# A change to a kernel

A Trainium2 kernel in Tile for eight cores. Each change is traced through the code before it is run; then its result is given, and at the end why.

## The reference

~~~python
import numpy as np
import jax
import jax.numpy as jnp
def _softmax(x, axis=-1):
    return jax.nn.softmax(x, axis=axis)
def _gelu(x):
    return jax.nn.gelu(x, approximate=True)
def _silu(x):
    return jax.nn.silu(x)
def _sigmoid(x):
    return jax.nn.sigmoid(x)
def _layernorm(x, axis=-1, eps=1e-05):
    m = jnp.mean(x, axis=axis, keepdims=True)
    v = jnp.var(x, axis=axis, keepdims=True)
    return (x - m) / jnp.sqrt(v + eps)
def _scatter_add(tgt, idx, src, axis=0):
    return tgt.at[idx].add(src)
def _segment_sum(src, seg, n):
    return jax.ops.segment_sum(src, seg, n)
kernel_name = 'mk_adj_resnorm_d2_adj_r2_3860de'
def setup_float32(seed: int=0):
    np.random.seed(seed)
    _w = jnp.asarray
    def _rec_inputs():
        import jax
        import jax.numpy as jnp
        _gk = jax.random.key(0)
        x = -0.000125 + 0.9999 * jax.random.normal(jax.random.fold_in(_gk, 1), (64, 128, 128), jnp.float32)
        _w = (1.0 + jnp.arange(128, dtype=jnp.float32)) ** (-0.5)
        _w = _w / _w.mean()
        _pij = jnp.clip(0.015625 * _w[:, None] * _w[None, :], 0.0, 1.0)
        _a = jax.random.uniform(jax.random.fold_in(_gk, 2), (128, 128)) < _pij
        _a = jnp.logical_or(_a, jnp.swapaxes(_a, -1, -2))
        _a = jnp.logical_or(_a, jnp.eye(128, dtype=bool))
        _af = _a.astype(jnp.float32)
        _af = _af * jax.random.uniform(jax.random.fold_in(_gk, 3), (128, 128), jnp.float32, 0.05, 0.000488281)
        adj = _af
        return (x, adj)
    x, adj = _rec_inputs()
    def _L0_gnn_setup():
        import jax, jax.numpy as jnp
        import numpy as np
        B, T, D, H = (64, 1024, 128, 128)
        MAX_SKIP = 4
        def _lstm_last(Wih, Whh, bih, bhh, xs):
            N, _, Hd = xs.shape
            bias = bih + bhh
            def step(carry, x_t):
                h, c = carry
                g = x_t @ Wih.T + h @ Whh.T + bias
                i, f, gg, o = jnp.split(g, 4, axis=-1)
                c = jax.nn.sigmoid(f) * c + jax.nn.sigmoid(i) * jnp.tanh(gg)
                h = jax.nn.sigmoid(o) * jnp.tanh(c)
                return ((h, c), None)
            init = (jnp.zeros((N, Hd), xs.dtype), jnp.zeros((N, Hd), xs.dtype))
            (h_last, _), _ = jax.lax.scan(step, init, jnp.swapaxes(xs, 0, 1))
            return h_last
        key = jax.random.key(0)
        ks = jax.random.split(key, 8)
        s = 0.05
        x = jax.random.normal(ks[0], (B, T, D), jnp.float32)
        adj = jax.random.uniform(ks[1], (T, T), jnp.float32) / T
        Wg0 = jax.random.normal(ks[2], (D, H), jnp.float32) * s
        bg0 = jnp.zeros((H,), jnp.float32)
        Wg1 = jax.random.normal(ks[3], (H, H), jnp.float32) * s
        bg1 = jnp.zeros((H,), jnp.float32)
        Wih = jax.random.normal(ks[4], (MAX_SKIP, 4 * H, H), jnp.float32) * s
        Whh = jax.random.normal(ks[5], (MAX_SKIP, 4 * H, H), jnp.float32) * s
        bih = jax.random.normal(ks[6], (MAX_SKIP, 4 * H), jnp.float32) * s
        bhh = jax.random.normal(ks[7], (MAX_SKIP, 4 * H), jnp.float32) * s
        return dict(x=x, adj=adj, Wg0=Wg0, bg0=bg0, Wg1=Wg1, bg1=bg1, Wih=Wih, Whh=Whh, bih=bih, bhh=bhh)
    _L0_gnn_all = _L0_gnn_setup()
    _L0_gnn_in = {k: v for k, v in _L0_gnn_all.items() if k in ('Wg0', 'bg0', 'Wg1', 'bg1', 'Wih', 'Whh', 'bih', 'bhh')}
    del _L0_gnn_all
    def _L1_gnn_setup():
        import jax, jax.numpy as jnp
        import numpy as np
        B, N, IN_DIM, OUT_DIM, H = (2, 2048, 128, 128, 4)
        HEAD_DIM = OUT_DIM // H
        EDGE_P = 0.01
        key = jax.random.key(0)
        k1, k2, k3 = jax.random.split(key, 3)
        h = jax.random.normal(k1, (B, N, IN_DIM), dtype=jnp.float32)
        W = jax.random.normal(k2, (IN_DIM, 3 * OUT_DIM), dtype=jnp.float32) / np.sqrt(IN_DIM)
        adj = (jax.random.uniform(k3, (N, N)) < EDGE_P).astype(jnp.float32)
        adj = jnp.maximum(adj, jnp.eye(N, dtype=jnp.float32))
        return {'h': h, 'W': W, 'adj': adj}
    _L1_gnn_all = _L1_gnn_setup()
    _L1_gnn_in = {k: v for k, v in _L1_gnn_all.items() if k in ('W',)}
    del _L1_gnn_all
    return {'x': x, 'adj': adj, 'L0_gnn_Wg0': _L0_gnn_in['Wg0'], 'L0_gnn_bg0': _L0_gnn_in['bg0'], 'L0_gnn_Wg1': _L0_gnn_in['Wg1'], 'L0_gnn_bg1': _L0_gnn_in['bg1'], 'L0_gnn_Wih': _L0_gnn_in['Wih'], 'L0_gnn_Whh': _L0_gnn_in['Whh'], 'L0_gnn_bih': _L0_gnn_in['bih'], 'L0_gnn_bhh': _L0_gnn_in['bhh'], 'L1_gnn_W': _L1_gnn_in['W']}
def reference_float32(x, adj, L0_gnn_Wg0, L0_gnn_bg0, L0_gnn_Wg1, L0_gnn_bg1, L0_gnn_Wih, L0_gnn_Whh, L0_gnn_bih, L0_gnn_bhh, L1_gnn_W):
    import jax
    import jax.numpy as jnp
    def _L0_gnn_ref(x, adj, Wg0, bg0, Wg1, bg1, Wih, Whh, bih, bhh):
        import jax, jax.numpy as jnp
        import numpy as np
        B, T, D, H = (64, 1024, 128, 128)
        MAX_SKIP = 4
        def _lstm_last(Wih, Whh, bih, bhh, xs):
            N, _, Hd = xs.shape
            bias = bih + bhh
            def step(carry, x_t):
                h, c = carry
                g = x_t @ Wih.T + h @ Whh.T + bias
                i, f, gg, o = jnp.split(g, 4, axis=-1)
                c = jax.nn.sigmoid(f) * c + jax.nn.sigmoid(i) * jnp.tanh(gg)
                h = jax.nn.sigmoid(o) * jnp.tanh(c)
                return ((h, c), None)
            init = (jnp.zeros((N, Hd), xs.dtype), jnp.zeros((N, Hd), xs.dtype))
            (h_last, _), _ = jax.lax.scan(step, init, jnp.swapaxes(xs, 0, 1))
            return h_last
        h = jax.nn.relu(jnp.einsum('ts,bsh->bth', adj, x @ Wg0 + bg0))
        h = jax.nn.relu(jnp.einsum('ts,bsh->bth', adj, h @ Wg1 + bg1))
        Bv, Tv, Hd = h.shape
        for p in range(1, MAX_SKIP + 1):
            nw = Tv // p
            wins = h[:, :nw * p, :].reshape(Bv * nw, p, Hd)
            last = _lstm_last(Wih[p - 1], Whh[p - 1], bih[p - 1], bhh[p - 1], wins)
            idx = jnp.arange(nw) * p + (p - 1)
            h = h.at[:, idx, :].set(last.reshape(Bv, nw, Hd))
        return h
    def _L1_gnn_ref(h, W, adj):
        import jax, jax.numpy as jnp
        import numpy as np
        B, N, IN_DIM, OUT_DIM, H = (2, 2048, 128, 128, 4)
        HEAD_DIM = OUT_DIM // H
        EDGE_P = 0.01
        Bn, Nn, _ = h.shape
        qkv = h @ W
        qkv = qkv.reshape(Bn, Nn, 3, H, HEAD_DIM).transpose(2, 0, 3, 1, 4)
        q, k, v = (qkv[0], qkv[1], qkv[2])
        mask = jnp.where(adj == 0, -jnp.inf, 0.0)
        scores = jnp.einsum('bhid,bhjd->bhij', q, k) / np.sqrt(HEAD_DIM) + mask
        attn = jax.nn.softmax(scores, axis=-1)
        out = jnp.einsum('bhij,bhjd->bhid', attn, v)
        return out.transpose(0, 2, 1, 3).reshape(Bn, Nn, OUT_DIM)
    x = _layernorm(x + _L0_gnn_ref(x, adj, L0_gnn_Wg0, L0_gnn_bg0, L0_gnn_Wg1, L0_gnn_bg1, L0_gnn_Wih, L0_gnn_Whh, L0_gnn_bih, L0_gnn_bhh), axis=-1)
    x = _layernorm(x + _L1_gnn_ref(x, L1_gnn_W, adj), axis=-1)
    return x
_drawn_inputs = setup_float32
def setup_float32(seed=0):
    import zlib
    import numpy as np
    out = dict(_drawn_inputs(seed))
    spreads = {'L0_gnn_bg0': (0.0, 0.8), 'L0_gnn_bg1': (0.0, 0.8)}
    factors = {'L0_gnn_Wg0': 8.0, 'L0_gnn_Wg1': 8.0, 'L0_gnn_Wih': 8.0, 'L0_gnn_Whh': 8.0}
    for name, (base, spread) in spreads.items():
        noise = np.random.default_rng([zlib.crc32(name.encode()), seed]).standard_normal(out[name].shape)
        drawn = base * np.exp(spread * noise) if base else spread * noise
        out[name] = jnp.asarray(drawn.astype(out[name].dtype))
    for name, factor in factors.items():
        out[name] = (out[name] * factor).astype(out[name].dtype)
    return out
def setup_inputs():
    return {k: jnp.asarray(v).astype(jnp.bfloat16) for k, v in setup_float32(0).items()}
def reference(**inputs):
    out = reference_float32(**{k: v.astype(jnp.float32) for k, v in inputs.items()})
    return jax.tree.map(lambda v: v.astype(jnp.bfloat16), out)
~~~

## The kernel

This version passes the check below.

~~~python
import numpy as np
from contextlib import ExitStack
import concourse.bass as bass
import concourse.tile as tile
from concourse import mybir
from concourse.libnrt import PhysicalAddress, get_dma_mask_from_physical, logical_to_physical_core_id
BF = mybir.dt.bfloat16
F32 = mybir.dt.float32
ACT = mybir.ActivationFunctionType
ALU = mybir.AluOpType
AX = mybir.AxisListType
NB = 8
GB = 2
NG = NB // GB
EPS = 1e-5
NEG = -1.0e30
NAT = (1, 0, 3, 2)
def input_shard_spec():
    return {"x": (("core_a", "core_b", "hbm"), None, None)}
def _targets(arm):
    r = arm.logical % 8
    dst_phys = logical_to_physical_core_id(arm.logical - r, arm.node_id_4)
    return r, dst_phys
def kernel(tc, ins, outs):
    nc = tc.nc
    x, adj = ins["x"], ins["adj"]
    Wih, Whh = ins["L0_gnn_Wih"], ins["L0_gnn_Whh"]
    bih, bhh = ins["L0_gnn_bih"], ins["L0_gnn_bhh"]
    W = ins["L1_gnn_W"]
    out = outs[0]
    es = ExitStack()
    with es:
        cst = es.enter_context(tc.tile_pool(name="cst", bufs=1))
        wk = es.enter_context(tc.tile_pool(name="wk", bufs=3))
        psL = es.enter_context(tc.tile_pool(name="psL", bufs=1, space=bass.MemoryType.PSUM))
        psM = es.enter_context(tc.tile_pool(name="psM", bufs=4, space=bass.MemoryType.PSUM))
        def mps(name, dt=F32):
            return psM.tile([128, 512 if dt == F32 else 1024], dt, name=name, tag="misc")
        adj_s = cst.tile([128, 128], BF, name="adj_s")
        nc.sync.dma_start(adj_s[:], adj[:, :])
        xn = [cst.tile([128, GB, 128], BF, name=f"xn{g}") for g in range(NG)]
        for g in range(NG):
            nc.sync.dma_start(xn[g][:], x[g * GB:(g + 1) * GB].rearrange("b t d -> t b d"))
        wg = cst.tile([128, 2, 128], BF, name="wg")
        nc.scalar.dma_start(wg[:, 0, :], ins["L0_gnn_Wg0"][:, :])
        nc.scalar.dma_start(wg[:, 1, :], ins["L0_gnn_Wg1"][:, :])
        bgb = cst.tile([128, 2, 128], BF, name="bgb")
        nc.scalar.dma_start(bgb[:, 0, :], ins["L0_gnn_bg0"][:].partition_broadcast(128))
        nc.scalar.dma_start(bgb[:, 1, :], ins["L0_gnn_bg1"][:].partition_broadcast(128))
        biasT = cst.tile([128, 4, 128], BF, name="biasT")
        nc.vector.memset(biasT[:], 0.0)
        nc.sync.dma_start(biasT[0:4], bih[:, :].rearrange("p (g h) -> g p h", g=4))
        nc.sync.dma_start(biasT[4:8], bhh[:, :].rearrange("p (g h) -> g p h", g=4))
        wihn = [cst.tile([128, 4, 128], BF, name=f"wihn{p}") for p in range(4)]
        whhn = [cst.tile([128, 4, 128], BF, name=f"whhn{p}") for p in range(4)]
        for p in range(4):
            nc.sync.dma_start(wihn[p][:], Wih[p].rearrange("(g r) d -> r g d", g=4))
            if p:
                nc.sync.dma_start(whhn[p][:], Whh[p].rearrange("(g r) d -> r g d", g=4))
        wn = cst.tile([128, 384], BF, name="wn")
        nc.sync.dma_start(wn[:], W[:, :])
        ident = cst.tile([128, 128], BF, name="ident")
        nc.gpsimd.memset(ident[:], 0.0)
        nc.gpsimd.affine_select(out=ident[:], in_=ident[:], compare_op=ALU.not_equal, fill=1.0, base=0,
                                pattern=[[-1, 128]], channel_multiplier=1)
        nident = cst.tile([128, 128], BF, name="nident")
        nc.vector.tensor_scalar(nident[:], ident[:], -1.0, None, op0=ALU.mult)
        sel = cst.tile([128, 4], BF, name="sel")
        for j in range(4):
            nc.vector.tensor_add(sel[:, j:j + 1], ident[:, NAT[j]:NAT[j] + 1], ident[:, NAT[j] + 4:NAT[j] + 5])
        hmask = cst.tile([128, 4], BF, name="hmask")
        nc.vector.tensor_reduce(hmask[:], ident[:].rearrange("p (h e) -> p h e", h=4), axis=AX.X, op=ALU.max)
        mh = cst.tile([128, 2], F32, name="mh")
        nc.vector.memset(mh[:], -0.5)
        mTz = [cst.tile([128, 128], BF, name=f"mTz{g}") for g in range(NG)]
        vaug = [cst.tile([128, GB, 4, 33], BF, name=f"vaug{g}") for g in range(NG)]
        for g in range(NG):
            nc.gpsimd.memset(mTz[g][:], 0.0)
            nc.gpsimd.memset(vaug[g][:, :, :, 32:33], 1.0)
        gath = [cst.tile([128, 8, GB * 128], BF, name=f"gath{g}") for g in range(NG)]
        for g in range(NG):
            nc.gpsimd.memset(gath[g][:], 0.0)
        adjT = cst.tile([128, 128], BF, name="adjT")
        pt = mps("padj", BF)
        nc.tensor.transpose(pt[:, :128], adj_s[:], ident[:])
        nc.vector.tensor_copy(adjT[:], pt[:, :128])
        mb = cst.tile([128, 128], BF, name="mb")
        nc.vector.tensor_scalar(mb[:], adj_s[:], 0.0, NEG, op0=ALU.is_equal, op1=ALU.mult)
        mbT = cst.tile([128, 128], BF, name="mbT")
        nc.vector.tensor_scalar(mbT[:], adjT[:], 0.0, NEG, op0=ALU.is_equal, op1=ALU.mult)
        wT = [cst.tile([128, 8, 128], BF, name=f"wT{p}") for p in range(4)]
        def prep_w(p):
            pw = mps(f"pw{p}", BF)
            nblk = 8 if p else 4
            for j in range(4):
                nc.tensor.transpose(pw[:, j * 128:(j + 1) * 128], wihn[p][:, NAT[j], :], ident[:])
                if p:
                    nc.tensor.transpose(pw[:, (4 + j) * 128:(5 + j) * 128], whhn[p][:, NAT[j], :], ident[:])
            nc.vector.tensor_copy(wT[p][:, :nblk, :], pw[:, :nblk * 128].rearrange("q (a b) -> q a b", b=128))
        hT = [cst.tile([128, GB, 128], BF, name=f"hT{g}") for g in range(NG)]
        GW = GB * 128
        def gcn(g):
            adjB = adjT[:].unsqueeze(1).broadcast_to([128, GB, 128])
            z = mps(f"z{g}")
            for b in range(GB):
                nc.tensor.matmul(z[:, b * 128:(b + 1) * 128], lhsT=xn[g][:, b, :], rhs=adjT[:], start=True, stop=True)
            zT = wk.tile([128, GW], BF, name="zT")
            nc.vector.tensor_copy(zT[:], z[:, :GW])
            h1 = mps(f"h1{g}")
            nc.tensor.matmul(h1[:, :GW], lhsT=wg[:, 0, :], rhs=zT[:], start=True, stop=False)
            nc.tensor.matmul(h1[:, :GW].rearrange("q (b t) -> q b t", b=GB), lhsT=bgb[:, 0, :], rhs=adjB, start=False, stop=True)
            h1T = wk.tile([128, GW], BF, name="h1T")
            nc.scalar.activation(h1T[:], h1[:, :GW], ACT.Relu)
            u2 = mps(f"u2{g}")
            for b in range(GB):
                nc.tensor.matmul(u2[:, b * 128:(b + 1) * 128], lhsT=h1T[:, b * 128:(b + 1) * 128], rhs=wg[:, 1, :], start=True, stop=True)
            u2n = wk.tile([128, GW], BF, name="u2n")
            nc.vector.tensor_copy(u2n[:], u2[:, :GW])
            h2 = mps(f"h2{g}")
            nc.tensor.matmul(h2[:, :GW].rearrange("q (b t) -> q b t", b=GB), lhsT=bgb[:, 1, :], rhs=adjB, start=True, stop=False, skip_group_check=True)
            for b in range(GB):
                nc.tensor.matmul(h2[:, b * 128:(b + 1) * 128], lhsT=u2n[:, b * 128:(b + 1) * 128], rhs=adjT[:], start=False, stop=True, skip_group_check=True)
            nc.scalar.activation(hT[g][:].rearrange("q b t -> q (b t)"), h2[:, :GW], ACT.Relu)
        last_act = [None]
        def lstm_level(g, p):
            nw = 128 // p
            N = GB * nw
            h = hT[g]
            def xs(t):
                return h[:, :, 0:nw * p].rearrange("q b (k p) -> q b k p", p=p)[:, :, :, t]
            def seg(ap):
                return ap.rearrange("q (b k) -> q b k", b=GB)
            hprev = None
            A = wk.tile([128, 5 * N], BF, name=f"A{g}", tag=f"A{g}", bufs=2)
            for t in range(p):
                first, lastt = t == 0, t == p - 1
                lo = 1 if first else 0
                ps = psL.tile([128, 512], F32, name=f"ps{g}_{p}_{t}", tag=f"gate{g}")
                if p == 1:
                    ps2 = mps(f"psg{g}")
                    spans = [(ps, [1, 2]), (ps2, [3])]
                else:
                    spans = [(ps, list(range(lo, 4)))]
                where = {}
                for tl, gates in spans:
                    n = len(gates)
                    nc.tensor.matmul(tl[:, :n * N].rearrange("q (a n) -> q a n", a=n), lhsT=biasT[:, p - 1, :],
                                     rhs=sel[:, gates[0]:gates[0] + n].unsqueeze(2).broadcast_to([128, n, N]),
                                     start=True, stop=False, skip_group_check=True)
                    for k, j in enumerate(gates):
                        dst = tl[:, k * N:(k + 1) * N]
                        where[j] = (tl, k)
                        nc.tensor.matmul(seg(dst), lhsT=wT[p - 1][:, j, :], rhs=xs(t), start=False, stop=first, skip_group_check=True)
                if not first:
                    for j in range(4):
                        tl, k = where[j]
                        nc.tensor.matmul(tl[:, k * N:(k + 1) * N], lhsT=wT[p - 1][:, 4 + j, :], rhs=hprev[:], start=False, stop=True, skip_group_check=True)
                tl, k = where[lo]
                nc.scalar.activation(A[:, lo * N:3 * N], tl[:, k * N:(k + 3 - lo) * N], ACT.Sigmoid)
                tl, k = where[3]
                nc.scalar.activation(A[:, 4 * N:], tl[:, k * N:(k + 1) * N], ACT.Tanh)
                if lastt:
                    ctile = wk.tile([128, N], BF, name=f"C{g}", tag=f"C{g}", bufs=2)
                    C = ctile[:]
                else:
                    An = wk.tile([128, 5 * N], BF, name=f"A{g}", tag=f"A{g}", bufs=2)
                    C = An[:, 3 * N:4 * N]
                if first:
                    nc.vector.tensor_mul(C, A[:, N:2 * N], A[:, 4 * N:])
                else:
                    P = wk.tile([128, 2 * N], BF, name=f"P{g}", tag=f"P{g}", bufs=2)
                    nc.vector.tensor_mul(P[:], A[:, 0:2 * N], A[:, 3 * N:])
                    nc.vector.tensor_add(C, P[:, :N], P[:, N:])
                T = wk.tile([128, N], BF, name=f"T{g}", tag=f"T{g}", bufs=2)
                last_act[0] = nc.scalar.activation(T[:], C, ACT.Tanh)
                if lastt:
                    nc.vector.tensor_mul(xs(p - 1), seg(A[:, 2 * N:3 * N]), seg(T[:]))
                else:
                    hprev = wk.tile([128, N], BF, name=f"H{g}", tag=f"H{g}", bufs=2)
                    nc.vector.tensor_mul(hprev[:], A[:, 2 * N:3 * N], T[:])
                    A = An
        def stats(src, g, nm):
            st = wk.tile([128, GB, 6], F32, name=f"st{nm}")
            mv = wk.tile([128, GB, 2], F32, name=f"mv{nm}")
            for b in range(GB):
                nc.vector.bn_stats(st[:, b, :], src(b))
                nc.vector.bn_aggr(mv[:, b, :], st[:, b, :])
            ve = wk.tile([128, GB], F32, name=f"ve{nm}")
            rs = wk.tile([128, GB], F32, name=f"rs{nm}")
            nc.gpsimd.tensor_scalar(ve[:], mv[:, :, 1], EPS, None, op0=ALU.add)
            nc.gpsimd.tensor_tensor(rs[:], ve[:], mh[:, :GB], op=ALU.pow)
            return mv, rs
        wqT = cst.tile([128, 2, 128], BF, name="wqT")
        wqz = cst.tile([128, 4, 128], BF, name="wqz")
        Mh = cst.tile([128, 4, 128], BF, name="Mh")
        def prep_qk():
            pq = mps("pq", BF)
            nc.tensor.transpose(pq[:, 0:128], wn[:, 0:128], ident[:])
            nc.tensor.transpose(pq[:, 128:256], wn[:, 128:256], ident[:])
            nc.vector.tensor_copy(wqT[:].rearrange("q a b -> q (a b)"), pq[:, :256])
            nc.vector.tensor_mul(wqz[:], wqT[:, 0, :].unsqueeze(1).broadcast_to([128, 4, 128]),
                                 hmask[:].unsqueeze(2).broadcast_to([128, 4, 128]))
            pm = mps("pm")
            for h in range(4):
                nc.tensor.matmul(pm[:, h * 128:(h + 1) * 128], lhsT=wqz[:, h, :], rhs=wqT[:, 1, :], start=True, stop=True)
            nc.vector.tensor_copy(Mh[:].rearrange("q a b -> q (a b)"), pm[:])
        x1 = [cst.tile([128, GB, 128], BF, name=f"x1{g}") for g in range(NG)]
        x1T = [cst.tile([128, GB, 128], BF, name=f"x1T{g}") for g in range(NG)]
        Gt = [cst.tile([128, 4, GB, 128], BF, name=f"Gt{g}") for g in range(NG)]
        def pre_attn(g):
            xh = mps(f"xh{g}")
            xv = xh[:, :GW].rearrange("q (b d) -> q b d", b=GB)
            nc.tensor.matmul(xv, lhsT=ident[:], rhs=xn[g][:], start=True, stop=False, skip_group_check=True)
            for b in range(GB):
                nc.tensor.matmul(xv[:, b, :], lhsT=hT[g][:, b, :], rhs=ident[:], start=False, stop=True, skip_group_check=True)
            mv, rs = stats(lambda b: xv[:, b, :], g, "a")
            for b in range(GB):
                nc.vector.tensor_scalar(x1[g][:, b, :], xv[:, b, :], mv[:, b, 0:1], rs[:, b:b + 1], op0=ALU.subtract, op1=ALU.mult)
            pt = mps(f"pt{g}", BF)
            for b in range(GB):
                nc.tensor.transpose(pt[:, b * 128:(b + 1) * 128], x1[g][:, b, :], ident[:])
            nc.vector.tensor_copy(x1T[g][:].rearrange("q a b -> q (a b)"), pt[:, :GW])
            for hh in range(2):
                gp = mps(f"gp{g}{hh}")
                for k in range(2):
                    nc.tensor.matmul(gp[:, k * GW:(k + 1) * GW], lhsT=Mh[:, hh * 2 + k, :], rhs=x1T[g][:].rearrange("q a b -> q (a b)"), start=True, stop=True)
                nc.vector.tensor_copy(Gt[g][:, hh * 2:hh * 2 + 2].rearrange("q a b c -> q (a b c)"), gp[:])
            vp = mps(f"vp{g}")
            for b in range(GB):
                nc.tensor.matmul(vp[:, b * 128:(b + 1) * 128], lhsT=x1T[g][:, b, :], rhs=wn[:, 256:384], start=True, stop=True)
            nc.scalar.copy(vaug[g][:, :, :, 0:32], vp[:, :GW].rearrange("q (b h e) -> q b h e", b=GB, h=4))
            m8 = wk.tile([128, GB * 4], BF, name="m8")
            for b in range(GB):
                sp = mps(f"sp{g}{b}")
                nc.tensor.matmul(sp[:].rearrange("q (h j) -> q h j", h=4), lhsT=ident[:], rhs=mb[:].unsqueeze(1).broadcast_to([128, 4, 128]),
                                 start=True, stop=False, skip_group_check=True)
                for h in range(4):
                    nc.tensor.matmul(sp[:, h * 128:(h + 1) * 128], lhsT=Gt[g][:, h, b, :], rhs=x1T[g][:, b, :], start=False, stop=True, skip_group_check=True)
                nc.vector.tensor_reduce(m8[:, b * 4:(b + 1) * 4], sp[:].rearrange("q (h j) -> q h j", h=4), axis=AX.X, op=ALU.max)
            pmt = mps(f"pmt{g}", BF)
            nc.tensor.transpose(pmt[:GB * 4, :128], m8[:], ident[:])
            nc.vector.tensor_copy(mTz[g][:GB * 4, :], pmt[:GB * 4, :128])
        scale = 1.0 / float(np.sqrt(32.0))
        ot = [cst.tile([128, GB, 128], BF, name=f"ot{g}") for g in range(NG)]
        def attn(g):
            pT = []
            for b in range(GB):
                st = mps(f"st{g}{b}")
                sv = st[:].rearrange("q (h i) -> q h i", h=4)
                nc.tensor.matmul(sv, lhsT=ident[:], rhs=mbT[:].unsqueeze(1).broadcast_to([128, 4, 128]), start=True, stop=False, skip_group_check=True)
                nc.tensor.matmul(sv, lhsT=x1T[g][:, b, :], rhs=Gt[g][:, :, b, :], start=False, stop=False, skip_group_check=True)
                for h in range(4):
                    k = b * 4 + h
                    nc.tensor.matmul(sv[:, h, :], lhsT=nident[:, k:k + 1].broadcast_to([128, 128]), rhs=mTz[g][:], start=False, stop=True, skip_group_check=True)
                pTt = wk.tile([128, 4, 128], BF, name="pT", bufs=4)
                e = nc.scalar.activation(pTt[:], sv, ACT.Exp, scale=scale)
                tc.add_manual_dep(e.ins, last_act[0].ins.name, mybir.DependencyInfo(mybir.DependencyClass.NoSync, mybir.DependencyReason.DATA), reason="table")
                pT.append(pTt)
            op = mps(f"op{g}")
            ov = op[:, :GB * 132].rearrange("q (b h e) -> q b h e", b=GB, h=4)
            for b in range(GB):
                for h in range(4):
                    nc.tensor.matmul(ov[:, b, h, :], lhsT=pT[b][:, h, :], rhs=vaug[g][:, b, h, :], start=True, stop=True, skip_group_check=True)
            rc = wk.tile([128, GB, 4], F32, name="rc")
            nc.vector.reciprocal(rc[:], ov[:, :, :, 32])
            y = wk.tile([128, GB, 128], BF, name="y")
            nc.vector.tensor_mul(y[:].rearrange("q b (h e) -> q b h e", h=4), ov[:, :, :, 0:32], rc[:].unsqueeze(3).broadcast_to([128, GB, 4, 32]))
            y2 = wk.tile([128, GB, 128], BF, name="y2")
            nc.vector.tensor_add(y2[:], y[:], x1[g][:])
            mv, rs = stats(lambda b: y2[:, b, :], g, "b")
            for b in range(GB):
                nc.vector.tensor_scalar(ot[g][:, b, :], y2[:, b, :], mv[:, b, 0:1], rs[:, b:b + 1], op0=ALU.subtract, op1=ALU.mult)
        prep_w(0)
        for g in range(NG):
            gcn(g)
            if g == 0:
                for p in range(1, 4):
                    prep_w(p)
                prep_qk()
        for g in range(NG):
            for p in range(1, 5):
                lstm_level(g, p)
        for g in range(NG):
            pre_attn(g)
        with tc.collective(replica_groups=[list(range(8))], shared_outs=[t[:] for t in gath], sems=NG) as cc:
            for g in range(NG):
                attn(g)
                orow = out[:, :, :].rearrange("(r b) t d -> t r b d", r=8)
                nc.sync.dma_start(orow[:, 0, g * GB:(g + 1) * GB, :], ot[g][:])
                for arm in tc.SwitchCoreId([mybir.EngineType.Pool]):
                    r, dst = _targets(arm)
                    pa = PhysicalAddress.from_phys(dst, node_id=arm.node_id_4)
                    mask = get_dma_mask_from_physical(arm.pa.phys, dst)
                    if r == 0:
                        if g == 0:
                            cc.wait_entry_barrier(synchronizes=[gath[0][:]])
                        inc = 0
                        for k in range(1, 8):
                            src = logical_to_physical_core_id(arm.logical + k, arm.node_id_4)
                            inc += bin(get_dma_mask_from_physical(src, dst)).count("1")
                        cc.wait_inc(cc.sems[g], inc, acquire=[gath[g][:]])
                    else:
                        cc.remote_dma(gath[g][:, r, :], ot[g][:].rearrange("q b d -> q (b d)"), remote_sem=cc.sems[g],
                                      pid=pa.pnc, routing_id=pa.rid, dma_engine_mask=mask)
                gv = gath[g][:, 1:8, :].rearrange("q r (b d) -> q r b d", b=GB)
                for b in range(GB):
                    nc.sync.dma_start(orow[:, 1:8, g * GB + b, :], gv[:, :, b, :])
~~~

## The check

Each version is built for the chip and then run in the instruction-level simulator with its race detector on. The run must end, and the outputs must be finite and agree with the reference within bounds. A version can fail by a data race, a semaphore race, a deadlock, NaN or inf, wrong values, a read of memory that it has not written, or a refusal by the build. The simulator fills memory that was never written with NaN and refuses most reads of bytes that still belong to an earlier tile. Tile gives a tile its slot at its first write; tiles of one tag take their slots in the order in which the code first writes them, while other ready work may be reordered; a deadlock over slots is found when the kernel is built.

## Change 1, to the kernel above

~~~diff
--- before.py
+++ after.py
@@ -14,6 +14,7 @@
 NG = NB // GB
 EPS = 1e-5
 NEG = -1.0e30
+STAG = 1.5
 NAT = (1, 0, 3, 2)
 def input_shard_spec():
     return {"x": (("core_a", "core_b", "hbm"), None, None)}
@@ -36,28 +37,33 @@
         psM = es.enter_context(tc.tile_pool(name="psM", bufs=4, space=bass.MemoryType.PSUM))
         def mps(name, dt=F32):
             return psM.tile([128, 512 if dt == F32 else 1024], dt, name=name, tag="misc")
+        nc.scalar.preload_act_table(ACT.Sigmoid)
         adj_s = cst.tile([128, 128], BF, name="adj_s")
+        xn = [cst.tile([128, GB, 128], BF, name=f"xn{g}") for g in range(NG)]
+        wg = cst.tile([128, 2, 128], BF, name="wg")
+        bgb = cst.tile([128, 2, 128], BF, name="bgb")
+        biasT = cst.tile([128, 4, 128], BF, name="biasT")
+        wihn = [cst.tile([128, 4, 128], BF, name=f"wihn{p}") for p in range(4)]
+        whhn = [cst.tile([128, 4, 128], BF, name=f"whhn{p}") if p else None for p in range(4)]
+        wn = cst.tile([128, 384], BF, name="wn")
+        def ld_x(g, eng):
+            eng.dma_start(xn[g][:], x[g * GB:(g + 1) * GB].rearrange("b t d -> t b d"))
+        nc.vector.memset(biasT[:], 0.0)
         nc.sync.dma_start(adj_s[:], adj[:, :])
-        xn = [cst.tile([128, GB, 128], BF, name=f"xn{g}") for g in range(NG)]
-        for g in range(NG):
-            nc.sync.dma_start(xn[g][:], x[g * GB:(g + 1) * GB].rearrange("b t d -> t b d"))
-        wg = cst.tile([128, 2, 128], BF, name="wg")
         nc.scalar.dma_start(wg[:, 0, :], ins["L0_gnn_Wg0"][:, :])
+        ld_x(0, nc.sync)
+        nc.scalar.dma_start(bgb[:, 0, :], ins["L0_gnn_bg0"][:].partition_broadcast(128))
+        nc.sync.dma_start(wihn[0][:], Wih[0].rearrange("(g r) d -> r g d", g=4))
         nc.scalar.dma_start(wg[:, 1, :], ins["L0_gnn_Wg1"][:, :])
-        bgb = cst.tile([128, 2, 128], BF, name="bgb")
-        nc.scalar.dma_start(bgb[:, 0, :], ins["L0_gnn_bg0"][:].partition_broadcast(128))
+        ld_x(1, nc.sync)
         nc.scalar.dma_start(bgb[:, 1, :], ins["L0_gnn_bg1"][:].partition_broadcast(128))
-        biasT = cst.tile([128, 4, 128], BF, name="biasT")
-        nc.vector.memset(biasT[:], 0.0)
-        nc.sync.dma_start(biasT[0:4], bih[:, :].rearrange("p (g h) -> g p h", g=4))
-        nc.sync.dma_start(biasT[4:8], bhh[:, :].rearrange("p (g h) -> g p h", g=4))
-        wihn = [cst.tile([128, 4, 128], BF, name=f"wihn{p}") for p in range(4)]
-        whhn = [cst.tile([128, 4, 128], BF, name=f"whhn{p}") for p in range(4)]
-        for p in range(4):
+        ld_x(2, nc.sync)
+        nc.scalar.dma_start(biasT[0:4], bih[:, :].rearrange("p (g h) -> g p h", g=4))
+        ld_x(3, nc.sync)
+        nc.scalar.dma_start(biasT[4:8], bhh[:, :].rearrange("p (g h) -> g p h", g=4))
+        for p in range(1, 4):
             nc.sync.dma_start(wihn[p][:], Wih[p].rearrange("(g r) d -> r g d", g=4))
-            if p:
-                nc.sync.dma_start(whhn[p][:], Whh[p].rearrange("(g r) d -> r g d", g=4))
-        wn = cst.tile([128, 384], BF, name="wn")
+            nc.sync.dma_start(whhn[p][:], Whh[p].rearrange("(g r) d -> r g d", g=4))
         nc.sync.dma_start(wn[:], W[:, :])
         ident = cst.tile([128, 128], BF, name="ident")
         nc.gpsimd.memset(ident[:], 0.0)
@@ -77,9 +83,7 @@
         for g in range(NG):
             nc.gpsimd.memset(mTz[g][:], 0.0)
             nc.gpsimd.memset(vaug[g][:, :, :, 32:33], 1.0)
-        gath = [cst.tile([128, 8, GB * 128], BF, name=f"gath{g}") for g in range(NG)]
-        for g in range(NG):
-            nc.gpsimd.memset(gath[g][:], 0.0)
+        gath = [nc.dram_tensor(f"gath{g}", [7, GB, 128, 128], BF) for g in range(NG)]
         adjT = cst.tile([128, 128], BF, name="adjT")
         pt = mps("padj", BF)
         nc.tensor.transpose(pt[:, :128], adj_s[:], ident[:])
@@ -179,6 +183,7 @@
                     hprev = wk.tile([128, N], BF, name=f"H{g}", tag=f"H{g}", bufs=2)
                     nc.vector.tensor_mul(hprev[:], A[:, 2 * N:3 * N], T[:])
                     A = An
+                yield
         def stats(src, g, nm):
             st = wk.tile([128, GB, 6], F32, name=f"st{nm}")
             mv = wk.tile([128, GB, 2], F32, name=f"mv{nm}")
@@ -266,10 +271,11 @@
             y = wk.tile([128, GB, 128], BF, name="y")
             nc.vector.tensor_mul(y[:].rearrange("q b (h e) -> q b h e", h=4), ov[:, :, :, 0:32], rc[:].unsqueeze(3).broadcast_to([128, GB, 4, 32]))
             y2 = wk.tile([128, GB, 128], BF, name="y2")
-            nc.vector.tensor_add(y2[:], y[:], x1[g][:])
+            eng = nc.gpsimd if g < NG - 1 else nc.vector
+            eng.tensor_add(y2[:], y[:], x1[g][:])
             mv, rs = stats(lambda b: y2[:, b, :], g, "b")
             for b in range(GB):
-                nc.vector.tensor_scalar(ot[g][:, b, :], y2[:, b, :], mv[:, b, 0:1], rs[:, b:b + 1], op0=ALU.subtract, op1=ALU.mult)
+                eng.tensor_scalar(ot[g][:, b, :], y2[:, b, :], mv[:, b, 0:1], rs[:, b:b + 1], op0=ALU.subtract, op1=ALU.mult)
         prep_w(0)
         for g in range(NG):
             gcn(g)
@@ -277,31 +283,32 @@
                 for p in range(1, 4):
                     prep_w(p)
                 prep_qk()
-        for g in range(NG):
+        def lstm(g):
             for p in range(1, 5):
-                lstm_level(g, p)
+                yield from lstm_level(g, p)
+        gens = [lstm(g) for g in range(NG)]
+        for _, g in sorted((k + STAG * g, g) for g in range(NG) for k in range(10)):
+            next(gens[g])
         for g in range(NG):
             pre_attn(g)
-        with tc.collective(replica_groups=[list(range(8))], shared_outs=[t[:] for t in gath], sems=NG) as cc:
+        with tc.collective(replica_groups=[list(range(8))], shared_outs=[t[:, :, :, :] for t in gath], sems=NG) as cc:
             for g in range(NG):
                 attn(g)
                 orow = out[:, :, :].rearrange("(r b) t d -> t r b d", r=8)
                 nc.sync.dma_start(orow[:, 0, g * GB:(g + 1) * GB, :], ot[g][:])
-                for arm in tc.SwitchCoreId([mybir.EngineType.Pool]):
+                for arm in tc.SwitchCoreId([mybir.EngineType.Pool, mybir.EngineType.SP]):
                     r, dst = _targets(arm)
                     pa = PhysicalAddress.from_phys(dst, node_id=arm.node_id_4)
                     mask = get_dma_mask_from_physical(arm.pa.phys, dst)
                     if r == 0:
                         if g == 0:
-                            cc.wait_entry_barrier(synchronizes=[gath[0][:]])
+                            cc.wait_entry_barrier(synchronizes=[gath[0][:, :, :, :]])
                         inc = 0
                         for k in range(1, 8):
                             src = logical_to_physical_core_id(arm.logical + k, arm.node_id_4)
                             inc += bin(get_dma_mask_from_physical(src, dst)).count("1")
-                        cc.wait_inc(cc.sems[g], inc, acquire=[gath[g][:]])
+                        cc.wait_inc(cc.sems[g], inc, acquire=[gath[g][:, :, :, :]])
+                        nc.sync.dma_start(out[:, :, :].rearrange("(r b) t d -> r b t d", r=8)[1:8, g * GB:(g + 1) * GB], gath[g][:, :, :, :])
                     else:
-                        cc.remote_dma(gath[g][:, r, :], ot[g][:].rearrange("q b d -> q (b d)"), remote_sem=cc.sems[g],
+                        cc.remote_dma(gath[g][r - 1].rearrange("b t d -> t b d"), ot[g][:], remote_sem=cc.sems[g],
                                       pid=pa.pnc, routing_id=pa.rid, dma_engine_mask=mask)
-                gv = gath[g][:, 1:8, :].rearrange("q r (b d) -> q r b d", b=GB)
-                for b in range(GB):
-                    nc.sync.dma_start(orow[:, 1:8, g * GB + b, :], gv[:, :, b, :])
~~~

### Trace

1. The hunks, in the diff's order.
 - `STAG = 1.5`: a Python constant.
 - Loads: `nc.scalar.preload_act_table(ACT.Sigmoid)` is added. Constant tiles are created earlier, DMAs are reordered between `nc.sync` and `nc.scalar`, both `biasT` loads move to `nc.scalar`, and `whhn[0]` becomes `None`.
 - `gath`: four SBUF tiles `[128, 8, 256]` with a zero memset become four DRAM tensors `[7, 2, 128, 128]`.
 - `lstm_level`: gains `yield` at the end of each `t` trip.
 - `attn`: the `y2` add and the final normalisation go to `nc.gpsimd` for g = 0..2 and stay on `nc.vector` for g = 3.
 - Driver: the four LSTM chains are interleaved by a sorted list.
 - Collective: `SwitchCoreId` gains SP. The output copy moves into the r = 0 arm as one DRAM-to-DRAM DMA, and the remote DMA targets `gath[g][r - 1]`.

2. Loads. Does every reader still follow its writer? `xn[0..3]` come from `ld_x(0..3, nc.sync)`, with the same slice as before. `wg` and `bgb` halves 0 and 1 are all loaded. `wihn[0]` is loaded alone and `wihn[1..3]` in `range(1, 4)`. `wn` and `adj_s` are loaded. Nothing is lost.

3. `whhn[0]` is `None`. In `prep_w`, `whhn[p]` is indexed only under `if p:`, and `nblk = 8 if p else 4` copies four blocks for p = 0. `wT[0][:, 4 + j, :]` is read only under `if not first`, and level 1 has only t = 0. No access to the missing tile exists.

4. `biasT`. `nc.vector.memset(biasT[:], 0.0)` is written first, then the ACT queue loads `biasT[0:4]` and `biasT[4:8]`. This is a write after write across a compute engine and a DMA. All three name the same tile, so the tile's history orders them. Rows 8..127 stay zero, and `sel` is nonzero only on rows NAT[j] and NAT[j]+4. The value is unchanged.

5. The table preload has no operand. Sigmoid's set also holds tanh, and relu is in every set, as the Trainium skill says on ScalarE's activation LUTs. A missing table would give wrong values, but the build inserts a load before activations that need one, so the hint cannot remove a required load. The body of `preload_act_table` is not printed, so its acceptance is not shown here.

6. Generator count. `lstm(g)` runs p = 1..4 with p trips each: 1 + 2 + 3 + 4 = 10 yields. The driver calls `next` for k = 0..9, ten times per g. Does the tenth call finish the work? The `yield` stands after `nc.vector.tensor_mul(xs(p - 1), ...)`, so the tenth call issues p = 4, t = 3 entirely, and no `StopIteration` is raised. Nothing follows that yield except the end of the loops.

7. Order by hand. Keys: g0 0..9, g1 1.5..10.5, g2 3..12, g3 4.5..13.5. First trips: g0 k0, g0 k1, g1 k0 (1.5), g0 k2, g1 k1 (2.5), g0 k3 (3), g2 k0 (3). Middle: at 6.0 g0 k6 then g2 k3; at 6.5 g1 k5. Last: g3 k9 at 13.5. Python locals `A` and `hprev` live in each generator, so chains do not mix.

8. Shared state between chains. Could interleaving tangle slots? Tags `A{g}`, `C{g}`, `P{g}`, `T{g}`, `H{g}` and `gate{g}` carry g. Within one g the write order is as before: A, then An by the cell product, then A = An. For p = 4, t = 1: `A` holds one slot and `An` the other. The slot for the next `An`, at t = 2, is the t = 1 tile's, whose last readers are `P` and the `hprev` product. Those do not wait on the later tile. No cycle.

9. PSUM. `gate0..gate3` at one buffer each take 4 banks, and `psM` takes 4, so 8 in all, as the bank count allows. At most one `ps` per g is live. `psg{g}` from tag `misc` is drawn in order g0, g1, g2, g3, and each is read by one Tanh and released without needing a later misc tile. No slot deadlock. Two groups in one bank: each tile's first matmul is `start=True` over the `n * N` columns, and the rest use `start=False`, unchanged within a tile.

10. `last_act[0]`. The last issued Tanh is g3's k9, the same instruction as before. The edges on `e.ins` point backwards to it, and no LSTM instruction depends on an Exp, so there is no cycle.

11. `hT` at `pre_attn(g)`. All forty steps are issued before the loop, so each reads the finished `hT[g]`.

12. `attn` on GpSimd. Does any operand lie in PSUM? `y`, `x1[g]`, `y2`, `mv`, `rs` and `ot[g]` are all SBUF tiles; the PSUM operand `ov` is read only by `nc.vector.reciprocal` and `nc.vector.tensor_mul`. The pointer scalars `mv[:, b, 0:1]` and `rs[:, b:b + 1]` are both F32 `[128, 1]`. Legal.

13. Same-engine order on Pool. The Trainium skill's GPSIMD page warns that consecutive Pool instructions are not a barrier between Q7 cores. The chain `ve`, `rs`, `ot` uses the same partitions throughout, and each Q7 core reads its own 16. `remote_dma` then reads all of `ot[g]`; that is a tile dependency needing the Pool completion semaphore, which Tile emits.

14. Pool blocking. On core 0, Pool waits in `cc.wait_inc` for g = 0 before it does attn(1)'s work. Do senders need core 0's later work? In the printed lines a sender's `remote_dma` for g depends on its own `ot[g]`, not on core 0's attention. Core 0 arrives at each wait after its own `ot`; its explicit `cc.wait_entry_barrier` stands under g = 0 only. No circular wait.

15. Removed memset. It gave `gath` row 0 and non-receivers' rows a value. Now core 0 reads `gath[g]` rows 0..6, and senders r = 1..7 write `gath[g][r - 1]`, so rows 0..6 are each written once. On other cores no line reads `gath`, since the copy is in the r == 0 arm. They no longer store zeros into output rows 1..7; the zeros of the passing version there could not have matched the reference, so those rows of other cores are not the judged result.

16. Shapes. Destination `gath[g][r - 1].rearrange("b t d -> t b d")` is `[128, 2, 128]`, source `ot[g][:]` is `[128, 2, 128]`. Meaning: b, t, d in order. The final copy's destination is `[1:8, 2g:2g+2]` of `[8, 8, 128, 128]`, so `[7, 2, 128, 128]`, matching. Row r - 1 lands at r. Each block is 32768 bf16, 64 KiB, far from the descriptor limit.

17. Semaphores. `inc` sums the mask bits over seven senders, and each g has its own `cc.sems[g]`. One sender posts one +1 per mask engine. Full count is required, so partial arrival cannot pass. Counts are unchanged by the new target.

18. Does the SP copy wait for Pool's `wait_inc`? `acquire=[gath[g][:, :, :, :]]` names the whole tensor and the DMA reads the same. If Tile tracks a raw DRAM tensor's accesses, the SP read follows the acquire, and SP is now in the arm's engine list as that instruction requires. Tile's handling of an untiled DRAM tensor is not printed; the same accesses are passed to `shared_outs`, which suggests it is tracked. It stays an open point.

19. Output overlap. `orow[:, 0, ...]` writes row 0 and the copy writes rows 1..7, disjoint. Different g write different b.

20. SBUF falls by 4 × 4096 bytes per partition for `gath` and by 1024 for `whhn[0]`, so there is no space question.

21. Weighing. No certain fault was found. The riskiest new access is SP's read of the DRAM `gath[g]`, closed by `cc.wait_inc(cc.sems[g], inc, acquire=...)` with the full count. The residual risks are a race there, or a builder refusal of the DRAM target or the preload. The forecast is a pass.

Verdict before the run: it passes the check (chance of passing: 77 in 100).

### Result

The version passed the check.

## Why change 1 passed

A near version produced NaN or inf:

~~~text
concourse.bass_interp.WorkerFailure: Worker process crashed during simulation: 8 (exit code 1)
Worker 8 raised bass_rust.NonfiniteError: gath0 has 229376 nan elements, 100%
~~~

From that version to this one:

~~~diff
--- before.py
+++ after.py
@@ -297,5 +297,5 @@
                 orow = out[:, :, :].rearrange("(r b) t d -> t r b d", r=8)
                 nc.sync.dma_start(orow[:, 0, g * GB:(g + 1) * GB, :], ot[g][:])
-                for arm in tc.SwitchCoreId([mybir.EngineType.Pool]):
+                for arm in tc.SwitchCoreId([mybir.EngineType.Pool, mybir.EngineType.SP]):
                     r, dst = _targets(arm)
                     pa = PhysicalAddress.from_phys(dst, node_id=arm.node_id_4)
@@ -309,6 +309,6 @@
                             inc += bin(get_dma_mask_from_physical(src, dst)).count("1")
                         cc.wait_inc(cc.sems[g], inc, acquire=[gath[g][:, :, :, :]])
+                        nc.sync.dma_start(out[:, :, :].rearrange("(r b) t d -> r b t d", r=8)[1:8, g * GB:(g + 1) * GB], gath[g][:, :, :, :])
                     else:
                         cc.remote_dma(gath[g][r - 1].rearrange("b t d -> t b d"), ot[g][:], remote_sem=cc.sems[g],
                                       pid=pa.pnc, routing_id=pa.rid, dma_engine_mask=mask)
-                nc.sync.dma_start(out[:, :, :].rearrange("(r b) t d -> r b t d", r=8)[1:8, g * GB:(g + 1) * GB], gath[g][:, :, :, :])
~~~

The change drops the zero fill of `gath` and makes it a DRAM tensor, so on the seven cores with r other than 0 the local `gath[g]` is never written. The place where this could break is the copy of `gath[g]` into `out`. It holds because the copy now stands under `if r == 0`, right after `cc.wait_inc(cc.sems[g], inc, acquire=[gath[g][:, :, :, :]])`; it reads an acquired buffer, so it waits for that arm's full count, after all seven senders have filled rows 0 to 6.

In the near version the same `nc.sync.dma_start` stood after the switch, so every core ran it. The message says that `gath0 has 229376 nan elements, 100%`: 7 × 2 × 128 × 128 = 229376, the whole tensor unwritten. It names worker 8 but no instruction. This copy is the only local read of `gath0`, and on the core with r = 0 it waits for the full count, so the unwritten tensor is that of a core with r other than 0.

In the passing kernel at the top the copy also ran on every core, and `nc.gpsimd.memset(gath[g][:], 0.0)` protected it. The deciding rule, a read of a bf16 DRAM tensor that was never written gives NaN, comes from the check's text and the message.

The trace in hindsight. Step 15 decided it: "On other cores no line reads `gath`, since the copy is in the r == 0 arm".

Step 14 is false: "On core 0, Pool waits in `cc.wait_inc`". By default that call executes nothing and holds no engine; later accesses to the `acquire=` buffers wait. The conclusion of no cycle stands.

Step 18 rested on unseen handling of an untiled DRAM tensor, and step 5 on the unprinted `preload_act_table`. The pass settles both for the build and simulator; the chip was not run.

To carry over. When a buffer loses its initial fill and only one core receives data in it, check that every read of it stands in the arm of the receiving core, behind the acquire.
